# A change to a kernel

A Trainium2 kernel in raw Bass. Each change is traced through the code before it is run; then its result is given, and at the end why.

## The inputs

From the reference program:

~~~python
kernel_name = 'mk_decoder_preln_d4_seqx_r8_9bbc5f'
~~~

The reference program's inputs, by name, type and shape:

~~~text
x: float32 [8, 128, 128]
ctx_2048: float32 [8, 120, 256]
mask_BxS2_if0: int32 [8, 120]
mask_BxS2_ik0: int32 [8, 120]
L0_attn_W_Q: float32 [128, 128]
L0_attn_W_K: float32 [128, 128]
L0_attn_W_V: float32 [128, 128]
L0_attn_W_O: float32 [128, 128]
L0_xattn_W_in: float32 [128, 128]
L0_xattn_b_in: float32 [128]
L0_xattn_g_res: float32 [128]
L0_xattn_g_init: float32 [256]
L0_ffn_gate_w: float32 [128, 8]
L0_ffn_gate_b: float32 [8]
L0_ffn_w1: float32 [8, 128, 512]
L0_ffn_b1: float32 [8, 512]
L0_ffn_w2: float32 [8, 512, 128]
L0_ffn_b2: float32 [8, 128]
L1_attn_ln1_g: float32 [128]
L1_attn_ln1_b: float32 [128]
L1_attn_ln2_g: float32 [128]
L1_attn_ln2_b: float32 [128]
L1_attn_W1: float32 [128, 512]
L1_attn_b1: float32 [512]
L1_attn_W2: float32 [512, 128]
L1_attn_b2: float32 [128]
L1_xattn_b: float32 [1]
L1_ffn_router_w: float32 [8, 128]
L1_ffn_router_b: float32 [8]
L1_ffn_lang_w: float32 [4, 128]
L1_ffn_lang_b: float32 [4]
L1_ffn_w1: float32 [8, 128, 512]
L1_ffn_b1: float32 [8, 512]
L1_ffn_w2: float32 [8, 512, 128]
L1_ffn_b2: float32 [8, 128]
L2_attn_W_in: float32 [128, 512]
L2_attn_conv_w: float32 [4, 256, 256]
L2_attn_conv_b: float32 [256]
L2_attn_W_x: float32 [256, 96]
L2_attn_W_dt: float32 [64, 256]
L2_attn_b_dt: float32 [256]
L2_attn_A_log: float32 [256, 16]
L2_attn_D: float32 [256]
L2_attn_W_out: float32 [256, 128]
L2_xattn_Wq: float32 [128, 1024]
L2_xattn_Wkv: float32 [256, 2048]
L2_xattn_null_kv: float32 [2, 64]
L2_xattn_Wout: float32 [1024, 128]
L2_xattn_ln_scale: float32 [128]
L2_xattn_ln_bias: float32 [128]
L2_ffn_shared_w1: float32 [256, 128]
L2_ffn_shared_w2: float32 [128, 256]
L2_ffn_expert_w1: float32 [8, 256, 128]
L2_ffn_expert_w2: float32 [8, 128, 256]
L2_ffn_router_w: float32 [8, 128]
L2_ffn_ln_gamma: float32 [128]
L2_ffn_ln_beta: float32 [128]
L3_attn_w_qkv: float32 [128, 384]
L3_attn_w_out: float32 [128, 128]
L3_xattn_W_in: float32 [128, 128]
L3_xattn_b_in: float32 [128]
L3_xattn_g_res: float32 [128]
L3_xattn_g_init: float32 [256]
L3_ffn_Wg: float32 [128, 8]
L3_ffn_bg: float32 [8]
L3_ffn_W1: float32 [8, 128, 512]
L3_ffn_b1: float32 [8, 512]
L3_ffn_W2: float32 [8, 512, 128]
L3_ffn_b2: float32 [8, 128]
~~~

## The kernel

This version passes the check below. Parts that the changes do not touch are left out, as marked.

~~~python
from contextlib import ExitStack
import numpy as np
import concourse.bass as bass
from concourse import mybir
F32 = mybir.dt.float32
F32R = mybir.dt.float32r
BF16 = mybir.dt.bfloat16
I32 = mybir.dt.int32
U16 = mybir.dt.uint16
ACT = mybir.ActivationFunctionType
ALU = mybir.AluOpType
AX = mybir.AxisListType
P = 128
B, S, D = 8, 128, 128
TOK = B * S
M, CTX = 120, 256
LN_EPS = 1e-5
HALF = 512
DEPOOL_EPS = 0.001
NEG = -1e30
PT0, OB, MB = 4, 6, 7
Q_SCALE = float(1.0 / np.sqrt(8.0))
def spin(k, pe, bank, n):
    for _ in range(n):
        pe.matmul(k.ps[:, bank, 0:P], k.ident, k.ident, start=True, stop=True)
class Signal:
    def __init__(self, sem):
        self.sem, self.total = sem, 0
# ... lines 29 to 32 left out
class Share:
    def __init__(self, sem, base):
        self.sem, self.base = sem, base
    def upto(self, n):
        return self.sem, n + self.base
class Chain:
    def __init__(self, eng, sem):
        self.eng, self.sem, self.base, self.n = eng, sem, 0, 0
        self.i, self.per = None, 0
# ... lines 42 to 65 left out
class Norm:
    def __init__(self, k, src=None, again=False, eps=LN_EPS, own=""):
        self.k, self.src, self.again, self.eps = k, k.x if src is None else src, again, eps
        self.var_ready = k.sig[own + "var_ready"].take(2)
        self.rstd_ready = k.sig[own + "rstd_ready"].take(2)
        self.xn_ready = k.sig[own + "xn_ready"].take(B)
# ... lines 72 to 106 left out
class Turn:
    def __init__(self, k, norm, banks=(PT0, PT0 + 1), scale=1.0, bias=0.0, padded=None, own=""):
        self.k, self.norm, self.banks = k, norm, banks
        self.scale, self.bias, self.padded = scale, bias, padded
        self.turned = k.sig[own + "x_turned"].take(2)
        self.xT_ready = k.sig[own + "xnT_ready"].take(2)
    def tensor_half(self, pe, h, bank=None, n=0):
        k = self.k
        for b in range(4 * h, 4 * h + 4):
            spin(k, pe, bank, n)
            pe.wait_ge(*self.norm.xn_ready.upto(b + 1))
            t = pe.transpose(k.ps[:, self.banks[h], b % 4 * P:(b % 4 + 1) * P], k.xn[:, b, :], k.ident)
        t.then_inc(self.turned.sem, 1)
    def tensor(self, pe):
        for h in range(2):
            self.tensor_half(pe, h)
    def scalar_half(self, act, h):
        k = self.k
        act.wait_ge(*self.turned.upto(h + 1))
        src, dst = k.ps[:, self.banks[h], :], k.xnT[:, h * HALF:(h + 1) * HALF]
        if self.padded is not None:
            src, dst = src.rearrange("p (b t) -> p b t", t=P), self.padded[:, 4 * h:4 * h + 4, 3:3 + P]
        act.activation(dst, src, ACT.Identity, scale=self.scale, bias=self.bias).then_inc(self.xT_ready.sem, 1)
    def scalar(self, act):
        for h in range(2):
# ... lines 132 to 140 stand in the diff
        self.hp = self.H // 2
        self.T = M if kind == "context" else S
        self.proj = kind in ("rope", "packed")
        self.v = k.ctx.rearrange("t (b n) -> t b n", b=B)[:, :, P:CTX] if kind == "context" else k.v_tok if self.proj else k.xn
        self.q_all = k.q_all if self.proj else k.xnT
        self.k_all = k.k_all if self.proj else k.ctxT[:, 0, :] if kind == "context" else k.xnT
        sig = k.sig
        n = self.STEPS
        self.clear = sig["at_clear"].take(1)
        self.vb_ready = sig["at_vb_ready"].take(B)
        self.kv_ready = sig["at_kv_ready"].take(B)
        self.s_done = sig["sa_s_done"].take(n)
        self.max_ready = sig["sa_max_ready"].take(n)
        self.p_ready = sig["sa_p_ready"].take(n)
        self.pt_done = sig["sa_pt_done"].take(n)
        self.pT_ready = sig["sa_pT_ready"].take(n)
        self.av_done = sig["sa_av_done"].take(n)
        self.o_ready = sig["sa_o_ready"].take(B)
        self.back_done = sig["sa_back_done"].take(B)
        self.on_ready = sig["sa_on_ready"].take(B)
        self.res_done = sig["sa_res_done"].take(B)
        if self.proj:
            self.ot_done = sig["sa_ot_done"].take(B)
            self.oT_ready = sig["at_oT_ready"].take(B)
            self.y_done = sig["sa_y_done"].take(B)
            self.v_ready = sig["at_v_ready"].take(2)
            self.vp_done = sig["at_vp_done"].take(2)
            self.qk_done = sig["at_qk_done"].take(8 if kind == "rope" else 4)
            self.turned_qk = sig["at_turned_qk"].take(4)
            self.q_ready = sig["at_q_ready"].take(2 if kind == "packed" else 0)
    def tensor(self, pe, tail=None):
        k = self.k
        if self.kind == "rope":
# ... lines 174 to 180 stand in the diff
            pe.wait_ge(*self.turned_qk.upto(4))
            self.setup.tensor_rows(pe)
        self.scores(pe, 1)
        if self.setup:
            spin(k, pe, PT0, 5)
# ... lines 186 to 192 stand in the diff
            if s == 1 and self.kind == "context":
                spin(k, pe, OB, 8)
            if projects:
                self.project_half(pe, 1)
            elif s + 2 < self.STEPS:
                self.scores(pe, s + 2)
            if s < self.STEPS:
                self.turn_weights(pe, s)
            if s == 0 and self.setup:
                self.setup.tensor_plug(pe)
            if 1 <= s <= self.STEPS:
                self.times_v(pe, s - 1)
            if projects:
                self.scores(pe, s + 2)
            if s == second:
                self.turn.tensor_half(pe, 1)
            if self.kind == "packed" and s >= self.STEPS:
                spin(k, pe, 2, 3)
# ... lines 211 to 219 left out
    def project(self, pe):
# ... lines 221 to 223 left out
        for h in range(2):
            if h:
                self.turn.tensor_half(pe, 1)
                pe.wait_ge(*self.setup.idxT_ready.upto(1))
            spin(k, pe, 6 if h else 5, 2)
            pe.wait_ge(*self.turn.xT_ready.upto(h + 1))
            for j, w in enumerate(k.l0_qk):
                pe.matmul(k.ps[:, 4 * h + j, :], w, k.xnT[:, h * HALF:(h + 1) * HALF], start=True, stop=True)\
# ... lines 232 to 234 left out
    def project_v(self, pe):
        k = self.k
        pe.wait_ge(*self.turned_qk.upto(2))
        for b in range(B):
            m = pe.matmul(k.ps[:, 2 + b // 4, b % 4 * P:(b % 4 + 1) * P], k.xnT[:, b * P:(b + 1) * P], k.l0_wvT,
# ... lines 240 to 242 left out
    def project_half(self, pe, h):
        k = self.k
        at = slice(h * HALF, (h + 1) * HALF)
        q_bank, k_bank, v_bank = (0, 1, MB) if h else (2, 3, OB)
        pe.wait_ge(*self.turn.xT_ready.upto(h + 1))
        if h:
            pe.wait_ge(*self.p_ready.upto(3))
        for w, bank in zip(k.l3_qk, (q_bank, k_bank)):
            pe.matmul(k.ps[:, bank, :], w, k.xnT[:, at], start=True, stop=True).then_inc(self.qk_done.sem, 1)
        for b in range(4 * h, 4 * h + 4):
            m = pe.matmul(k.ps[:, v_bank, b % 4 * P:(b % 4 + 1) * P], k.xnT[:, b * P:(b + 1) * P], k.l3_wv,
                          start=True, stop=True)
        m.then_inc(self.vp_done.sem, 1)
    def scores(self, pe, s):
# ... lines 257 to 264 left out
        if s == 4 and self.kind == "packed":
# ... lines 266 to 269 left out
        mask = self.kind != "packed"
        for o in out if mask else ():
            if self.kind == "context":
# ... lines 273 to 282 left out
    def turn_weights(self, pe, s):
# ... lines 284 to 287 left out
        for j in range(self.hp):
            t = pe.transpose(k.ps[0:self.T, PT0 + j // 4, j % 4 * P:(j % 4 + 1) * P], k.pair[s % 2][:, j, 0:self.T], k.ident)
        t.then_inc(self.pt_done.sem, 1)
    def times_v(self, pe, s):
# ... lines 292 to 294 left out
        if i == 0:
# ... lines 296 to 302 left out
            else:
                pe.wait_ge(*self.turn.xT_ready.upto(1))
# ... lines 305 to 309 left out
        for j, g, slot in order:
            m = pe.matmul(k.ps[32 * g:32 * g + 32, OB, i * P:(i + 1) * P], k.v_block[b % 2][0:self.T, i * self.hp + j, :],
                          k.pT[s % 2][0:self.T, j, :], start=slot == 0, stop=slot == last)
        m.then_inc(self.av_done.sem, 1)
    def back(self, pe, b):
# ... lines 315 to 318 left out
        else:
            pe.wait_ge(*self.turn.xT_ready.upto(2))
# ... lines 321 to 325 left out
        for i in range(2):
            t = pe.transpose(k.ps[:, MB, i * P:(i + 1) * P], k.o_aug[:, i * P:(i + 1) * P], k.ident)
        t.then_inc(self.back_done.sem, 1)
    def turn_outputs(self, pe, b):
# ... lines 330 to 333 left out
        pe.transpose(k.ps[:, MB, 2 * P:3 * P], k.o_tok, k.ident).then_inc(self.ot_done.sem, 1)
    def project_outputs(self, pe, b):
        k = self.k
        pe.wait_ge(*self.oT_ready.upto(b + 1))
        pe.matmul(k.ps[:, MB, 3 * P:4 * P], k.oT, k.l0_woT if self.kind == "rope" else k.l3_wo, start=True, stop=True)\
            .then_inc(self.y_done.sem, 1)
    def first_parts(self, dve):
        k = self.k
        if self.kind == "packed":
# ... lines 343 to 345 left out
        else:
            dve.wait_ge(*self.turn.xT_ready.upto(1))
        self.query_key_parts(dve, k.dchain, 0)
        self.key_blocks(dve, 0)
    def vector(self, dve, after, tail=None):
# ... lines 351 to 366 left out
        behind = 0 if self.kind == "packed" else 2
        for s in range(self.STEPS + (5 if self.kind == "packed" else late)):
            projects = self.kind == "packed" and s == 2
# ... lines 370 to 383 left out
            if s == {"rope": None, "packed": 0}.get(self.kind, 1):
                self.norm.normal(dve, 1)
# ... lines 386 to 389 left out
            if s % 2 == 0 and s >= late + behind:
                b = (s - late - behind) // 2
                dve.wait_ge(*self.res_done.upto(b + 1))
                token_stats(k, dve, src, (b,))
            if s == late + 6 + behind:
                after.variance(dve, 0)
            if s == late + {"packed": 7, "rope": 10}.get(self.kind, 9):
                after.normal(dve, 0)
        if behind:
# ... lines 399 to 405 left out
    def keys(self, dve, h):
        k = self.k
        four = lambda v: v.rearrange("p (b t) -> p b t", t=S)
# ... lines 409 to 437 left out
    def turned_weights(self, dve, s):
# ... lines 439 to 443 left out
        dve.tensor_copy(k.pT[s % 2][0:self.T, :, :].rearrange("t h q -> t (h q)")[:, 0:n],
                        k.ps[0:self.T, PT0:PT0 + 2, :].rearrange("t u n -> t (u n)")[:, 0:n]).then_inc(self.pT_ready.sem, 1)
    def outputs_normal(self, dve, b):
# ... lines 447 to 450 left out
        v = k.ps[:, MB, 0:2 * P].rearrange("q (h w) -> q h w", w=2 * self.dh)
# ... lines 452 to 455 left out
    def residual(self, dve, b):
        k = self.k
        base, dst = (k.xn, k.r) if self.kind == "self" else (k.x, k.x)
        if self.proj:
            dve.wait_ge(*self.y_done.upto(b + 1))
            src = k.ps[:, MB, 3 * P:4 * P]
# ... lines 462 to 465 left out
    def pool(self, pool, after, first, then=None):
        k, c = self.k, self.k.pchain
        if self.kind != "rope":
            pool.wait_ge(*self.turn.xT_ready.upto(1))
        if self.kind == "packed":
            pool.wait_ge(*self.behind.o_done.upto(self.behind.items))
# ... lines 472 to 482 left out
        if self.kind == "packed":
# ... lines 484 to 494 left out
        else:
            self.query_key_parts(pool, c, 1)
            self.key_blocks(pool, 1)
            self.norm.power(pool, 1)
# ... lines 499 to 514 left out
    def query_key_parts(self, eng, c, b):
# ... lines 516 to 518 left out
        if b == 4:
            eng.wait_ge(*self.turn.xT_ready.upto(2))
            if self.kind == "packed":
# ... lines 522 to 537 left out
    def values_of(self, pool, b):
# ... lines 539 to 541 left out
        if b == 4 and self.kind == "packed":
# ... lines 543 to 551 left out
    def scalar(self, act, tail=None):
        if self.kind == "rope":
            self.setup.scalar_index(act)
            self.turn.scalar_half(act, 1)
# ... lines 556 to 560 left out
        for s in range(2, self.STEPS + 4):
            if s < self.STEPS:
                self.weights(act, s)
            if s == {"rope": None, "packed": 2}.get(self.kind, 3):
                self.turn.scalar_half(act, 1)
            if s == 3 and self.kind == "packed":
# ... lines 567 to 575 left out
    def values(self, act, h):
        k = self.k
        bank = (OB, MB)[h] if self.kind == "packed" else 2 + h
# ... lines 579 to 597 left out
    def outputs(self, act, b):
        k = self.k
        act.wait_ge(*self.av_done.upto(2 * b + 2))
        if b:
            act.wait_ge(*self.back_done.upto(b))
        act.activation(k.o_aug, k.ps[:, OB, 0:2 * P], ACT.Copy).then_inc(self.o_ready.sem, 1)
    def outputs_turned(self, act, b):
        k = self.k
        act.wait_ge(*self.ot_done.upto(b + 1))
        if b:
            act.wait_ge(*self.y_done.upto(b))
        act.activation(k.oT, k.ps[:, MB, 2 * P:3 * P], ACT.Copy).then_inc(self.oT_ready.sem, 1)
class Experts:
    def __init__(self, k, norm, turn, kind):
        self.k, self.norm, self.turn, self.kind = k, norm, turn, kind
        self.nf = 2 if kind == "bit" else 4
# ... lines 614 to 620 stand in the diff
            first = ["shared", 0, 1, 2] if kind == "bit" else [0, 1]
            split = 3 if kind == "bit" else 6
            self.order = [(e, h) for h in range(2) for e in first] + [(e, h) for e in range(first[-1] + 1, split) for h in range(2)] + \
                [(e, h) for h in range(2) for e in range(split, 8)]
        self.items = len(self.order)
        self.last = [max(n for n, it in enumerate(self.order) if it[1] == h) for h in range(2)]
        self.second_at = {"bit": 3, "dense": 0, "gelu": 1, "gate": 1}.get(kind, 0)
        sig = k.sig
        self.h_done = sig["ff_h_done"].take(self.items * self.nf)
        self.h_ready = sig["ff_h_ready"].take(self.items * self.nf)
        self.singles = 4 if kind == "gate" else 1
        self.o_done = sig["ff_o_done"].take(self.items + self.singles - 1)
        self.acc_done = sig["ff_acc_done"].take(self.items + self.singles - 1)
# ... lines 634 to 645 left out
        if self.b2:
# ... lines 647 to 649 left out
            self.b2_done = sig["ff_b2_done"].take(1)
        if self.across:
            crossing = sum(e in self.across for e, _ in self.order)
            self.high_ready = sig["su_idx_ready_or_ff_high_ready"].take(2 * crossing)
            self.low_ready = sig["su_edges_ready_or_ff_low_ready"].take(2 * crossing)
            self.w2_split = [sig[("su_pick_ready_or_ff_w2_split0", "su_plug_ready_or_ff_w2_split1")[p]].take(sum(e % 2 == p for e in self.across)) for p in range(2)]
# ... lines 656 to 659 left out
        if kind in ("gelu", "gate", "bit"):
            self.l_ready = sig["ff_l_ready"].take(1 if kind == "gate" else 2)
            self.e_ready = sig["ff_e_ready"].take(1 if kind == "gate" else 2)
    def index(self, e, h):
        return self.order.index((e, h))
    def bank(self, n, j):
        return (4 + n % 2, 0, 1, 2)[j] if self.singles == 4 and n == self.items - 1 else 4 + n % 2
    def last_of(self, e):
        return max(self.index(e, h) for h in range(2))
    def crosses(self, n):
        return n < self.items and self.order[n][0] in self.across
    def place(self, n):
        return sum(self.crosses(m) for m in range(n))
    def sync(self, sp, w1, w2, before=()):
        for other in before:
            sp.wait_ge(*other.o_done.upto(other.items))
        if self.kind == "dense":
            self.load_w1(sp, w1, 1)
            self.load_w2(sp, w2, 1)
            return
        for e in range(2):
            self.load_w1(sp, w1[e], e)
            self.load_w2(sp, w2[e], e)
# ... lines 683 to 688 stand in the diff
            self.load_w1(sp, w1[e], e)
            if e - 2 in self.across:
                sp.wait_ge(*self.w2_split[e % 2].upto((e - 2) // 2))
            else:
                sp.wait_ge(*self.o_done.upto(self.last_of(e - 2) + 1))
            self.load_w2(sp, w2[e], e)
            if e >= 4 and self.across:
                for n in {4: (8, 9), 5: (10, 11), 6: (12,), 7: (14,)}[e]:
                    self.spread_gate(sp, n)
    def store_gates(self, sp):
        k = self.k
        sp.wait_ge(*self.wT_ready.upto(1))
        sp.dma_start(k.gate_rows[self.kind].rearrange("e t s -> t e s"), k.wT_small).then_inc(self.gates_stored.sem, 16)
        sp.wait_ge(*self.gates_stored.upto(16))
    def spread_gate(self, sp, n):
# ... lines 704 to 706 left out
        if i >= 4:
            before = [m for m in range(self.items) if self.crosses(m)][i - 4]
            sp.wait_ge(*self.acc_done.upto(before + 1))
        row = k.gate_rows[self.kind][e, 4 * h:4 * h + 4, :].rearrange("t s -> (t s)")
# ... lines 711 to 715 left out
    def tensor(self, pe, tail=None, beside=None):
# ... lines 717 to 721 left out
        for n in range(self.items):
            if n == self.second_at:
                self.turn.tensor_half(pe, 1)
                if self.kind in ("bit", "gate"):
# ... lines 726 to 730 left out
                if self.kind == "gelu":
# ... lines 732 to 734 left out
            if n + 1 < self.items:
                self.layer1(pe, n + 1)
                if n == self.second_at and self.kind in ("relu", "gate"):
# ... lines 738 to 742 left out
            if self.across and n == 2:
                self.turn_weights(pe)
            if self.across and n == 13:
# ... lines 746 to 748 left out
            elif self.kind != "dense" and not (self.kind in ("bit", "gate") and n == self.second_at):
                self.layer2(pe, n)
            if self.b2 and not self.across and n == 2:
# ... lines 752 to 754 left out
    def route_logits(self, pe, h):
        k = self.k
        R = {"gelu": 12}.get(self.kind, 8)
        bank = 2 + h if self.kind == "bit" else 6
        pe.wait_ge(*self.turn.xT_ready.upto(h + 1))
        for t in range(4 * h, 4 * h + 4):
            m = pe.matmul(k.ps[:, bank, 16 * t:16 * t + R], k.xnT[:, t * P:(t + 1) * P], k.router[self.kind],
# ... lines 762 to 767 left out
    def biases(self, pe):
# ... lines 769 to 774 left out
        m.then_inc(self.b2_done.sem, 1)
# ... lines 776 to 794 left out
    def layer2(self, pe, n):
        k = self.k
        e, h = self.order[n]
        if n >= 2:
            pe.wait_ge(*self.acc_done.upto(n - 1))
        if self.kind == "dense":
            pe.wait_ge(*self.turn.xT_ready.upto(h + 1))
# ... lines 802 to 809 left out
        for j in range(4):
            if self.across and n == self.items - 1 and j == 2:
# ... lines 812 to 817 left out
            if j == 3 or n == self.items - 1 and self.singles == 4:
                m.then_inc(self.o_done.sem, 1)
    def layer2_across(self, pe, n):
        k = self.k
        p, i = self.order[n][0] % 2, self.place(n)
        pe.wait_ge(*self.acc_done.upto(n - 1))
# ... lines 824 to 840 left out
    def residual(self, pe, n, j):
        k = self.k
        at = self.order[n][1] * HALF + j * P
        pe.matmul(k.ps[:, 4 + n % 2, j * P:(j + 1) * P], k.xnT[:, at:at + P], k.ident, start=True, stop=False)
    def scalar(self, act, rates=None, beside=None):
        k = self.k
        for n in range(self.items):
            if n == self.second_at + 1:
                self.turn.scalar_half(act, 1)
                if self.kind == "gelu":
# ... lines 851 to 853 left out
            if n == 3 and self.kind == "gelu":
# ... lines 855 to 863 left out
            if n == 2 and self.kind == "gate":
# ... lines 865 to 868 left out
    def exponentials(self, act, r, arg):
        act.wait_ge(*self.l_ready.upto(r + 1))
        act.activation(arg[:, :, :], arg[:, :, :], ACT.Exp, scale=-1.0 if self.kind == "gate" else 1.0)\
# ... lines 872 to 888 left out
    def vector_start(self, dve, split_first=True):
# ... lines 890 to 894 left out
        self.norm.normal(dve, 1)
# ... lines 896 to 900 left out
    def split_x(self, dve, h):
        dve.wait_ge(*self.turn.xT_ready.upto(h + 1))
        self.split(dve, self.k.dchain, self.k.xnT, self.x_high, self.x_low, h * HALF).then_inc(self.x_split.sem, 1)
    def vector(self, dve, after=None, done=None, last=None):
# ... lines 905 to 908 left out
        for n in range(self.items):
# ... lines 910 to 913 left out
            if self.across and n in self.last:
# ... lines 915 to 925 left out
            for e in self.across:
                if n == self.last_of(e - 2):
                    self.split_w2(dve, c, e)
            if self.b2 and n == 3:
                dve.wait_ge(*self.b2_done.upto(1))
                dve.wait_ge(*self.acc_done.upto(4))
# ... lines 932 to 934 left out
            if after is not None and n in self.last:
                h = self.last.index(n)
                dve.wait_ge(*self.acc_done.upto(n + 1))
# ... lines 938 to 954 left out
        before = [m for m in range(n) if self.crosses(m)]
# ... lines 956 to 966 left out
    def add_across(self, dve, n):
# ... lines 968 to 973 left out
        last = not any(self.crosses(m) and self.order[m][1] == h for m in range(n + 1, self.items))
        dve.tensor_tensor(total if first else k.gated, k.ps[:, 4 + n % 2, :], k.gate_wide[i % 4], ALU.mult)\
            .then_inc(self.acc_done.sem, 1)
        dve.wait_ge(*self.acc_done.upto(n + 1))
        if not first:
            ins = dve.tensor_tensor(total, total, k.gated, ALU.add)
# ... lines 980 to 999 left out
    def add(self, dve, n, acc):
# ... lines 1001 to 1003 left out
        if n:
            dve.wait_ge(*self.acc_done.upto(n))
# ... lines 1006 to 1011 left out
        else:
            for j in range(4):
                t = 4 * h + j
                single = n == self.items - 1 and self.singles == 4
# ... lines 1016 to 1020 left out
                if single and j < 3:
                    ins.then_inc(self.acc_done.sem, 1)
        ins.then_inc(self.acc_done.sem, 1)
    def route(self, dve):
# ... lines 1025 to 1032 left out
        if self.kind == "gate":
# ... lines 1034 to 1040 left out
        if self.kind == "gelu":
# ... lines 1042 to 1062 left out
        if self.kind == "relu":
# ... lines 1064 to 1099 left out
class Depool:
    def __init__(self, k, norm, turn, w_inT, setup=None):
        self.k, self.norm, self.turn, self.w_inT, self.setup = k, norm, turn, w_inT, setup
        self.banks = (2, 3) if setup else (1, PT0 + 1)
        self.y_done = k.sig["dp_y_done"].take(2)
# ... lines 1105 to 1114 left out
    def tensor_half(self, pe, h):
        k = self.k
        pe.wait_ge(*self.turn.xT_ready.upto(h + 1))
        for b in range(4 * h, 4 * h + 4):
            m = pe.matmul(k.ps[:, self.banks[h], b % 4 * P:(b % 4 + 1) * P], k.xnT[:, b * P:(b + 1) * P], self.w_inT,
# ... lines 1120 to 1126 left out
class AfterNorm:
    def __init__(self, k, gain, bias, eps=LN_EPS):
        self.k, self.gain, self.bias, self.eps = k, gain, bias, eps
        self.var_ready = k.sig["other_var_ready"].take(2)
        self.rstd_ready = k.sig["other_rstd_ready"].take(2)
        self.bias_in = k.sig["an_bias_in"].take(1)
# ... lines 1133 to 1161 left out
class Mamba:
    N, K, C = 16, 4, 2
    ASIDE, LEAD = (5, 9, 13, 19, 27, 31), 5
    def __init__(self, k, norm, turn):
        self.k, self.norm, self.turn = k, norm, turn
# ... lines 1167 to 1214 left out
    def tensor(self, pe, beside):
# ... lines 1216 to 1232 left out
        spin(k, pe, 7, 3)
        self.steps_of(pe, 1)
        pe.wait_ge(*self.bc_ready.upto(2))
        for s in range(2):
            pe.wait_ge(*self.delta_ready.upto(3))
            self.spread_b(pe, s)
            spin(k, pe, 5, 4 if s else 0)
            pe.wait_ge(*self.delta_ready.upto(4))
            self.spread_c(pe, s)
            spin(k, pe, 5, 5 if s else 3)
# ... lines 1243 to 1265 left out
    def tensor_win(self, pe):
        k = self.k
        k.arrived(pe, "mamba")
        for c in range(2):
            t = pe.transpose(k.ps[:, PT0 + 1, c * P:(c + 1) * P], k.mb_win[:, c * P:(c + 1) * P], k.ident)
        t.then_inc(self.win_turned.sem, 1)
    def tensor_taps(self, pe):
        k = self.k
        for j in range(2):
            for c in range(2):
                m = pe.matmul(k.ps[:, (MB, PT0)[j], :].rearrange("p (a o) -> p a o", a=2), k.mb_winT[:, c, :],
# ... lines 1277 to 1279 left out
    def scalar_win(self, act):
        k = self.k
        act.wait_ge(*self.win_turned.upto(1))
        act.activation(k.mb_winT, k.ps[:, PT0 + 1, 0:2 * P].rearrange("p (c d) -> p c d", c=2), ACT.Copy)\
            .then_inc(self.winT_ready.sem, 1)
    def scalar_taps(self, act):
        k = self.k
        act.wait_ge(*self.taps_done.upto(2))
        for j in range(2):
            act.activation(k.mb_taps[:, 2 * j:2 * j + 2, :], k.ps[:, (MB, PT0)[j], :].rearrange("p (a o) -> p a o", a=2), ACT.Copy)\
# ... lines 1290 to 1306 left out
    def pad_rest(self, dve, h):
        k, t = self.k, self.turn
# ... lines 1309 to 1312 left out
    def pool_split(self, pool, ffn):
        k = self.k
        taps, win = k.mb_taps, k.mb_win[:, 2 * P:4 * P]
        pool.wait_ge(*self.norm.xn_ready.upto(4))
        pool.wait_ge(*ffn.h_done.upto(ffn.items * ffn.nf))
# ... lines 1318 to 1320 left out
        pool.wait_ge(*ffn.o_done.upto(ffn.items - 1))
# ... lines 1322 to 1431 left out
    def gates(self, act, h):
        k = self.k
        for c in range(2):
            act.wait_ge(*self.in_done.upto(2 * h + c + 1))
            act.activation(k.gate[:, c, h * HALF:(h + 1) * HALF], k.ps[:, 6 - 2 * c + h, :], ACT.Silu)                .then_inc(self.gate_ready.sem, 1)
# ... lines 1437 to 1449 left out
    def decay(self, act, s):
        k, c = self.k, s // self.N
        act.activation(k.dA[s % 2][:, :, 1:S], k.delta[:, c, :].rearrange("p (b t) -> p b t", t=S)[:, :, 1:S],
# ... lines 1453 to 1459 left out
    def last_of(self, c):
        return self.k.s[c][:, :].rearrange("p (b t) -> p b t", t=S)[:, :, S - 1]
    def vector(self, dve, after, beside):
# ... lines 1463 to 1492 left out
        self.gated(dve)
# ... lines 1494 to 1515 left out
    def gated(self, dve):
# ... lines 1517 to 1521 left out
        for b in range(B):
# ... lines 1523 to 1525 left out
            t = dve.scalar_tensor_tensor(k.yg[:, 1, at], k.ps[:, 4 + b // 4, b % 4 * P:(b % 4 + 1) * P],
                                         k.s_last[:, 1, b:b + 1], k.gate[:, 1, at], ALU.add, ALU.mult)
            if b % 4 == 3:
                t.then_inc(self.yg_ready.sem, 1)
    def pool(self, pool):
# ... lines 1531 to 1535 left out
        pool.wait_ge(*self.norm.xn_ready.upto(B))
# ... lines 1537 to 1540 left out
        for s in range(self.steps):
# ... lines 1542 to 1553 left out
            if s == self.N + 1:
                pool.wait_ge(*self.y_read.upto(2))
                v = k.yg[:, 0, :].rearrange("p (b t) -> p b t", t=S)
                k.pchain.step(pool.tensor_tensor(v, v, bcast(k.s_last[:, 0, :], 2, S), ALU.add))
            if s == self.N + 3:
                pool.wait_ge(*self.gate_ready.upto(4))
                k.pchain.settle()
                pool.tensor_tensor(k.yg[:, 0, :], k.yg[:, 0, :], k.gate[:, 0, :], ALU.mult).then_inc(self.yg_ready.sem, 1)
# ... lines 1562 to 1566 left out
class WideCross:
# ... lines 1568 to 1571 left out
    KEYS0, VALUES0 = (2, 3), (OB, PT0 + 1)
    def __init__(self, k, norm, turn):
        self.k, self.norm, self.turn = k, norm, turn
        sig = k.sig
        n = self.STEPS
        self.clear = sig["wc_clear"].take(1)
        self.split = sig["su_raw_used_or_wc_split"].take(2)
        self.q_done = sig["wc_q_done"].take(n)
        self.k_done = sig["wc_k_done"].take(n)
        self.v_done = sig["wc_v_done"].take(n)
        self.q_ready = sig["wc_q_ready"].take(n)
        self.k_ready = sig["wc_k_ready"].take(n)
        self.v_ready = sig["wc_v_ready"].take(n)
        self.s_done = sig["wc_s_done"].take(n)
        self.max_ready = sig["wc_max_ready"].take(n)
        self.p_ready = sig["wc_p_ready"].take(n)
        self.rec_ready = sig["wc_rec_ready"].take(self.SUMMED)
        self.pn_ready = sig["wc_pn_ready"].take(self.SUMMED)
        self.scaled_ready = sig["su_idxT_ready_or_wc_scaled"].take(n - self.SUMMED)
        self.pt_done = sig["wc_pt_done"].take(n)
        self.pT_ready = sig["wc_pT_ready"].take(n)
        self.av_done = sig["wc_av_done"].take(n)
        self.o_ready = sig["wc_o_ready"].take(n)
        self.y_done = sig["wc_y_done"].take(B)
        self.y_ready = sig["wc_y_ready"].take(B)
    def sync(self, sp, null_v):
        k = self.k
        sp.wait_ge(*self.turn.xT_ready.upto(2))
        sp.dma_start(k.wv[M:M + 1, :].rearrange("o (h d) -> o h d", h=self.H), bcast(null_v, 1, self.H))\
            .then_inc(k.loads["null_v"], 16)
    def pool(self, pool, norm, after):
        k = self.k
        pool.wait_ge(*self.turn.xT_ready.upto(2))
# ... lines 1605 to 1608 left out
        norm.pool_bias(pool)
# ... lines 1610 to 1613 left out
        norm.power(pool, 0)
        after.power(pool, 0)
    def tensor(self, pe, turn, ffn):
        k = self.k
        self.turn.tensor_half(pe, 0)
        self.first_keys(pe, 3)
        self.turn.tensor_half(pe, 1)
        pe.wait_ge(*self.turn.xT_ready.upto(1))
# ... lines 1622 to 1624 left out
        for s in range(-2, self.STEPS + 2):
# ... lines 1626 to 1661 left out
            if s == 14:
                pe.wait_ge(*self.p_ready.upto(self.STEPS))
                turn.tensor_half(pe, 0)
# ... lines 1665 to 1675 left out
    def queries(self, pe, s):
        k = self.k
        b, v = s // 2, s % 2
        if b == B // 2:
            pe.wait_ge(*self.turn.xT_ready.upto(2))
# ... lines 1681 to 1688 left out
        for j in range(4):
            c = 4 * v + j
            m = pe.matmul(k.ps[:, self.SHARED, j * P:(j + 1) * P], k.wq[:, c * P:(c + 1) * P], k.xnT[:, b * P:(b + 1) * P],
# ... lines 1692 to 1700 left out
    def project_values(self, pe, s, bank):
        k = self.k
        b, v = s // 2, s % 2
        x, w, low = slice(b * M, (b + 1) * M), slice(v * HALF, (v + 1) * HALF), slice(TOK + v * HALF, TOK + (v + 1) * HALF)
# ... lines 1705 to 1722 left out
    def turn_weights(self, pe, s, r):
# ... lines 1724 to 1731 left out
        for j in range(4 * r, 4 * r + 4):
            t = pe.transpose(k.ps[0:self.T, PT0 + r, j % 4 * P:(j % 4 + 1) * P], k.pair[s % 2][:, j, 0:self.T], k.ident)
        if r:
            t.then_inc(self.pt_done.sem, 1)
    def times_v(self, pe, s):
# ... lines 1737 to 1742 left out
        for j in range(4):
            for r in range(2):
                h = 2 * (4 * v + j) + r
                m = pe.matmul(k.ps[64 * r:64 * r + 64, OB, j * P:(j + 1) * P], k.wv[0:self.T, h * self.DH:(h + 1) * self.DH],
# ... lines 1747 to 1758 left out
    def vector(self, dve, norm, after, ffn):
        k = self.k
        self.queries_in(dve, 0)
        for s in range(-2, self.STEPS + 2):
# ... lines 1763 to 1772 left out
            if s >= 4 and s % 2 == 0:
# ... lines 1774 to 1777 left out
                norm.centre(dve, b // 4, (b,))
            if s == 10:
                norm.variance(dve, 0)
            if s == 11:
                norm.add_of(dve, 0, (0, 1))
            if s == 12:
                norm.add_of(dve, 0, (2, 3))
# ... lines 1785 to 1793 left out
        norm.variance(dve, 1)
        norm.centre(dve, 1, (B - 1,))
    def split_context(self, dve):
# ... lines 1797 to 1800 left out
        for high, w in ((k.wide_k_high, slice(0, TOK)), (k.wide_v_high, slice(TOK, 2 * TOK))):
# ... lines 1802 to 1826 left out
    def turned(self, dve, s):
# ... lines 1828 to 1831 left out
        dve.tensor_copy(k.wpT[s % 2][0:self.T, :, :].rearrange("t h q -> t (h q)"),
                        k.ps[0:self.T, PT0:PT0 + 2, :].rearrange("t u n -> t (u n)")).then_inc(self.pT_ready.sem, 1)
# ... lines 1834 to 1837 left out
    def scalar_first(self, act):
        for c in range(3):
            self.keys_in(act, 0, c, self.KEYS0[c % 2])
        self.turn.scalar_half(act, 0)
        self.keys_in(act, 0, 3, self.KEYS0[1])
        self.turn.scalar_half(act, 1)
        self.keys_in(act, 0, 4, self.KEYS0[0])
    def scalar(self, act, turn):
        for s in range(-2, self.STEPS + 2):
# ... lines 1847 to 1860 left out
            if s == 14:
                turn.scalar_half(act, 0)
# ... lines 1863 to 1882 left out
    def outputs(self, act, s):
# ... lines 1884 to 1888 left out
        act.activation(k.woT[:, 4 * v:4 * v + 4, :].rearrange("p c t -> p (c t)"), k.ps[:, OB, :], ACT.Copy)\
# ... lines 1890 to 1898 left out
def constants():
    f = np.float32
    theta = (f(1.0) / f(10000.0) ** (np.arange(0, 8, 2, dtype=f) / f(8))).astype(f)
    angle = np.outer(np.arange(S, dtype=f), theta).astype(f)
# ... lines 1903 to 1912 left out
    off = np.arange(S)[:, None] - np.arange(S)[None, :]
# ... lines 1914 to 1917 left out
class Setup:
    def __init__(self, k):
        self.k = k
        t = lambda name, n: k.sig["su_" + name].take(n)
        self.w_turned = k.sig["su_w_turned_or_mb_low_ready"].take(2)
        self.w_ready = k.sig["su_w_ready_or_gate_in0"].take(2)
        self.flipped = k.sig["su_flipped_or_gate_in2"].take(1)
        self.small_turned = k.sig["su_small_turned_or_mb_split"].take(2)
        self.small_ready = k.sig["su_small_ready_or_gate_in1"].take(2)
        self.idx_ready = k.sig["su_idx_ready_or_ff_high_ready"].take(1)
        self.idx_turned = k.sig["su_idx_turned_or_gate_in3"].take(1)
        self.idxT_ready = k.sig["su_idxT_ready_or_wc_scaled"].take(1)
        self.edges_ready = k.sig["su_edges_ready_or_ff_low_ready"].take(1)
        self.count_done = k.sig["su_count_done_or_gates_stored"].take(1)
        self.edge_ready = t("edge_ready", 1)
        self.plug_done = t("plug_done", 1)
        self.plug_ready = k.sig["su_plug_ready_or_ff_w2_split1"].take(1)
        self.pick_ready = k.sig["su_pick_ready_or_ff_w2_split0"].take(1)
        self.pick_turned = k.sig["su_pick_turned_or_ff_sum_turned"].take(2)
        self.pickT_ready = t("pickT_ready", 2)
        self.ctx_turned = k.sig["other_x_turned"].take(4)
        self.ctxT_ready = k.sig["other_xnT_ready"].take(4)
        self.ms_ready = k.sig["su_ms_ready_or_ff_folded"].take(1)
        self.ctxn_ready = k.sig["other_xn_ready"].take(1)
        self.spread_done = k.sig["su_spread_done_or_mb_spread_kept"].take(2)
        self.patches_ready = k.sig["su_patches_ready_or_mb_driven_aside"].take(2)
        self.pooled_done = t("pooled_done", 2)
        self.raw_ready = k.sig["su_raw_ready_or_mb_aside_in"].take(2)
        self.raw_used = k.sig["su_raw_used_or_wc_split"].take(2)
        self.keyrow = t("keyrow", 1)
    def tensor_first(self, pe):
        k = self.k
        k.arrived(pe, "first")
        spin(k, pe, 5, 7)
# ... lines 1952 to 1974 left out
    def vector_first(self, dve):
# ... lines 1976 to 1987 left out
        c.link(dve.tensor_scalar(k.lens[:, :], k.cum[:, :], 0.0, float(S), ALU.is_lt, ALU.mult))
# ... lines 1989 to 2155 left out
class BitWeights:
    def __init__(self, k):
        self.k = k
        t = lambda name, n: k.sig["bw_" + name].take(n)
        self.scale_ready = t("scale_ready", 1)
        self.rounded = t("rounded", 1)
        self.turned = t("turned", 9)
        self.in_sbuf = t("in_sbuf", 9)
# ... lines 2164 to 2204 left out
class Arena:
    def __init__(self, tensor):
        self.tensor, self.at, self.most = tensor, 0, 0
# ... lines 2208 to 2241 left out
ROUNDED_WORDS = 9 * 256 + 4 * 512 + 32 + 2048
WORK_WORDS = 14848
SHARED_WORDS = 3 * 1024 + 2048 + 2 * 960 + 6144
KEEP_WORDS = 53200 - WORK_WORDS - ROUNDED_WORDS - SHARED_WORDS
PRESETS = 8
def decoder(nc, a, out):
    ctx = ExitStack()
    with ctx:
        k = Kit()
        k.sig = {n: Signal(ctx.enter_context(nc.semaphore(n))) for n in SIGNALS}
        k.loads = {n: ctx.enter_context(nc.semaphore("ld_" + n)) for n in LOADS}
        k.w1_loaded = [Signal(ctx.enter_context(nc.semaphore(f"w1_loaded{p}"))) for p in range(2)]
        k.w2_loaded = [Signal(ctx.enter_context(nc.semaphore(f"w2_loaded{p}"))) for p in range(2)]
# ... lines 2255 to 2261 stand in the diff
        k.pooled_ready = k.sig["su_pooled_ready"].take(1)
        keep = Arena(ctx.enter_context(nc.sbuf_tensor("keep", [P, KEEP_WORDS], F32)))
        with nc.sbuf_tensor("shared", [P, SHARED_WORDS], F32) as plain:
            shared = Arena(plain)
        shared_rounded = Arena(ctx.enter_context(nc.sbuf_tensor("shared_rounded", [P, SHARED_WORDS], F32R)))
        with nc.sbuf_tensor("work", [P, WORK_WORDS], F32) as plain:
            work = Arena(plain)
        work_rounded = Arena(ctx.enter_context(nc.sbuf_tensor("work_rounded", [P, WORK_WORDS], F32R)))
        k.ps = ctx.enter_context(nc.psum_tensor("banks", [P, 8, HALF], F32))
        early = keep.take(3 * P + 6)
        k.ident, k.cosT, k.sinT = (early[:, j * P:(j + 1) * P] for j in range(3))
        k.head_of4, k.head_of2 = early[:, 3 * P:3 * P + 4], early[:, 3 * P + 4:3 * P + 6]
        lower = keep.take(64)
# ... lines 2275 to 2278 left out
        k.xnT = keep.take(TOK)
# ... lines 2280 to 2287 left out
        k.router = {"relu": gates[:, 0, :], "gate": gates[:, 1, :], "gelu": k.routerT[:, 0:12], "bit": k.routerT[:, 12:20]}
# ... lines 2289 to 2292 left out
        k.router_b = {"relu": bias[:, 0:8], "gelu": bias[:, 8:16], "gate": bias[:, 16:24], "bit": bias[:, 28:36]}
# ... lines 2294 to 2298 left out
        blocks = shared.take(3, TOK)
        k.wide_v_high = shared_rounded.take(2, TOK)
        shared_rounded.take(TOK)
        k.b2_blocks = {n: blocks[0:64, j, :] for j, n in enumerate(("relu", "gelu", "gate"))}
# ... lines 2303 to 2325 left out
        k.gate_wide = [beyond[:, 0, :], beyond[:, 1, :], blocks[:, 0, 0:HALF], blocks[:, 0, HALF:TOK]]
# ... lines 2327 to 2332 left out
        k.wide_k_high = rounded.take(2, TOK)
        k.bc_full, k.bc, k.bc_low = parts[:, 0:TOK], parts[64:128, 0:TOK], parts[96:128, 0:TOK]
# ... lines 2335 to 2339 left out
        k.x_parts, k.bit_x_parts = ([v[:, j * TOK:(j + 1) * TOK] for j in range(2)] for v in (k.bit_w1T, parts))
# ... lines 2341 to 2347 left out
        k.q_all, k.k_all, k.v_tok = work.take(TOK), work.take(TOK), work.take(B, D)
# ... lines 2349 to 2353 left out
        k.w_raw = k.terms[0][:, TOK:TOK + 6 * P].rearrange("p (a b) -> p a b", a=6)
# ... lines 2355 to 2361 left out
        k.three = k.pT4[1][:, 2, 0:P // 2].bitcast(BF16)[0:96, :]
        k.pick = k.pooled_raw.rearrange("p b t -> p (b t)")[:, 0:B * M].rearrange("p (b t) -> p b t", b=B)
        k.ctx_n = k.r
        k.pickT, k.patches = k.terms[1][:, 0:TOK], k.terms[1][:, TOK:2 * TOK]
        k.pooled3 = k.pooled_raw
        after_attention = work.at
        k.v_block = [work.take(16, 32) for _ in range(2)]
        k.pT = [work.take(8, P) for _ in range(2)]
        work.rewind(after_attention)
        k.hT = [work.take(4, HALF) for _ in range(2)]
        work.rewind(0)
        k.more, k.same, k.rank, k.wT_route = work.take(B, 8, 8), work.take(B, 8, 8), work.take(B, 8), work.take(P)
        k.bit_up, k.bit_down = work.take(2 * P), work.take(2 * P)
        work_rounded.rewind(work.at)
# ... lines 2376 to 2382 stand in the diff
        k.wpT = [work.take(8, P) for _ in range(2)]
        work.rewind(0)
        work.take(2, TOK)
        runs_at = work.at
        work.rewind(0)
        k.gate, k.u = work.take(2, TOK), work.take(2, TOK)
        k.delta, k.du, k_sC = work.take(2, TOK), work.take(2, TOK), work.take(2, TOK)
        at = work.at
        aside = work.take(2, TOK)
        k.aside = [aside[:, j, :] for j in range(2)]
        s2 = work.take(2, TOK)
        work.rewind(at)
        k.wv = work.take(16 * 64)
        runs = [work.take(7, 4 * (M + 1))]
        work.rewind(2 * TOK)
# ... lines 2398 to 2405 left out
        work_rounded.rewind(8 * TOK)
        k.taps_low, k.win_high, k.win_low = work_rounded.take(4, 2 * P), work_rounded.take(2 * P), work_rounded.take(2 * P)
        k.taps_high = parts[:, TOK:2 * TOK].rearrange("p (n o) -> p n o", n=4)
        k.dA = [k.u[:, c, :].rearrange("p (b t) -> p b t", t=S) for c in range(2)]
# ... lines 2410 to 2412 left out
        k.cb = [k.xnT, k.r[:, :, :].rearrange("p b d -> p (b d)")]
        k.mb_taps = k.mb_conv.rearrange("p n o -> p (n o)")[:, 0:4 * 2 * P].rearrange("p (n o) -> p n o", n=4)
        k.mb_winT = k.p[0][:, 0:2, :]
        k.s_lasts = k.w1[0][:, 0:2 * 16 * B].rearrange("p (c n b) -> p c n b", c=2, b=B)
        k.wT_small = k.wT_route[0:64, :]
        col = lambda name: k.cols[:, COL[name]:COL[name] + 1]
        setup = Setup(k)
        bits = BitWeights(k)
        n0 = Norm(k)
        t0 = Turn(k, n0)
        l0_attn = Attention(k, n0, t0, "rope", setup)
        n1 = Norm(k, again=True)
        t1 = Turn(k, n1, scale=col("g_res0"))
        l0_cross = Depool(k, n1, t1, k.wT[:, 4, :], setup)
        n2 = Norm(k)
        t2 = Turn(k, n2)
# ... lines 2429 to 2435 stand in the diff
        l1_after = AfterNorm(k, k.wide["ln2_g"], k.wide["ln2_b"])
        n6 = Norm(k)
        t6 = Turn(k, n6, (OB, MB), scale=1.0 / np.sqrt(16.0))
        l1_cross = Attention(k, n6, t6, "context")
        n7 = Norm(k)
        t7 = Turn(k, n7, (0, PT0 + 1))
        l1_ffn = Experts(k, n7, t7, "gelu")
        n8 = Norm(k)
        t8 = Turn(k, n8, (OB, MB), padded=k.pad_high)
        l2_mamba = Mamba(k, n8, t8)
        n9 = Norm(k)
        t9 = Turn(k, n9)
        l2_cross = WideCross(k, n9, t9)
        l2_after = AfterNorm(k, k.wide["ln_scale"], k.wide["ln_bias"], eps=1e-6)
# ... lines 2450 to 2453 left out
        t12 = Turn(k, n12, (OB, MB))
        l3_attn = Attention(k, n12, t12, "packed", behind=l2_ffn)
        n13 = Norm(k, again=True)
        t13 = Turn(k, n13, (0, PT0), scale=col("g_res3"))
        l3_cross = Depool(k, n13, t13, k.wT[:, 5, :])
        n14 = Norm(k, own="other_")
        t14 = Turn(k, n14, (0, MB), own="other_")
        l3_ffn = Experts(k, n14, t14, "gate")
        block = ctx.enter_context(nc.Block())
        @block.sync
        def _(sp):
# ... lines 2465 to 2526 left out
            l0_ffn.sync(sp, a["L0_ffn_w1"], a["L0_ffn_w2"])
            l1_dense.sync(sp, a["L1_attn_W1"], a["L1_attn_W2"], before=(l0_ffn,))
# ... lines 2529 to 2536 left out
            sp.wait_ge(*l3_ffn.acc_done.upto(l3_ffn.last[0] + 1))
            sp.dma_start(out[0:4].rearrange("b s d -> s b d"), k.x[:, 0:4, :]).then_inc(stored, 16)
            for b in range(4, B):
                sp.wait_ge(*l3_ffn.acc_done.upto(l3_ffn.last[1] + b - 3))
# ... lines 2541 to 2603 left out
        def _(pe):
# ... lines 2605 to 2614 left out
            spin(k, pe, OB, 10)
            l0_ffn.tensor(pe, tail=lambda pe: t3.tensor_half(pe, 0))
            l1_attn.tensor(pe, tail=lambda pe, j: t4.tensor_half(pe, 0) if j == -1 else None)
            spin(k, pe, 1, 2)
            l2_mamba.tensor_win(pe)
            l1_dense.tensor(pe, beside=lambda pe, n: pe.wait_ge(*l2_mamba.winT_ready.upto(1)) if n < 0 else None)
            pe.wait_ge(*setup.keyrow.upto(1))
            t6.tensor_half(pe, 0)
            l2_mamba.tensor_taps(pe)
            l1_cross.tensor(pe, tail=lambda pe, j: t7.tensor_half(pe, 0) if j == -1 else None)
            spin(k, pe, 1, 3)
            l1_ffn.tensor(pe, tail=lambda pe: t8.tensor_half(pe, 0))
            bits.tensor(pe)
            t8.tensor_half(pe, 1)
            pe.wait_ge(*bits.in_sbuf.upto(9))
            l2_mamba.tensor(pe, l2_cross)
            l2_cross.tensor(pe, t11, l2_ffn)
            l2_ffn.tensor(pe, beside=packed_first)
            l3_attn.tensor(pe, tail=depool_first)
# ... lines 2634 to 2642 stand in the diff
        def dense_sums(dve):
            for h in range(2):
                if h:
                    n6.normal(dve, 0)
                l1_dense.add(dve, h, k.r)
                dve.wait_ge(*l1_dense.acc_done.upto(h + 1))
                token_stats(k, dve, k.r, range(4 * h, 4 * h + 4))
                l1_after.variance(dve, h)
                if h:
                    l1_cross.first_parts(dve)
                l1_after.centre(dve, h)
                if h:
                    l1_cross.maxima(dve, 0)
                l1_after.add(dve, h, n6)
        @block.vector
        def _(dve):
# ... lines 2659 to 2678 left out
            l0_ffn.split_x(dve, 0)
# ... lines 2680 to 2682 left out
            l0_ffn.vector_start(dve, split_first=False)
            bits.vector(dve)
            l0_ffn.vector(dve, n3, done=beside_relu, last=lambda dve: l1_attn.maxima(dve, 0))
            l1_attn.vector(dve, n4, tail=lambda dve, j: l1_dense.split_x(dve, 0) if j == 0 else None)
# ... lines 2687 to 2711 left out
        def _(act):
# ... lines 2713 to 2723 left out
            l0_ffn.scalar(act)
            t3.scalar_half(act, 0)
            l1_attn.scalar(act, tail=lambda act, j: t4.scalar_half(act, 0) if j < 0 else None)
# ... lines 2727 to 2742 left out
        def _(pool):
# ... lines 2744 to 2749 left out
            l0_attn.pool(pool, n1, l0_ffn)
# ... lines 2751 to 2753 left out
            n3.power(pool, 0)
            l1_attn.pool(pool, n4, l1_dense, l1_after.pool_bias)
# ... lines 2756 to 2770 left out
def kernel(**inputs):
    import concourse.bacc as _bacc
    from concourse.bass_utils import run_bass_kernel_spmd as _run
    arrays = {f"in_{name}_dram": np.ascontiguousarray(v) for name, v in inputs.items()}
# ... lines 2775 to 2777 left out
    for name, v in arrays.items():
        args[name[3:-5]] = nc.dram_tensor(name, v.shape, mybir.dt.from_np(v.dtype), kind="ExternalInput").ap()
    out = nc.dram_tensor("out_0_dram", (B, S, D), F32, kind="ExternalOutput").ap()
    decoder(nc, args, out)
    return _run(nc, [arrays], core_ids=[0]).results[0]["out_0_dram"]
~~~

## The check

Each version is built for the chip and then run in the instruction-level simulator with its race detector on. The run must end, and the outputs must be finite and agree with the reference within bounds. A version can fail by a data race, a semaphore race, a deadlock, NaN or inf, wrong values, a read of memory that it has not written, or a refusal by the build. The simulator fills memory that was never written with NaN and refuses most reads of bytes that still belong to an earlier tile.

## Change 1, to the kernel above

~~~diff
--- before.py
+++ after.py
@@ -132,9 +132,9 @@
             self.scalar_half(act, h)
 class Attention:
     STEPS = 2 * B
-    def __init__(self, k, norm, turn, kind, setup=None, behind=None):
+    def __init__(self, k, norm, turn, kind, setup=None, behind=None, mixture=None):
         self.k, self.norm, self.turn, self.kind = k, norm, turn, kind
-        self.setup, self.behind = setup, behind
+        self.setup, self.behind, self.mixture = setup, behind, mixture
         self.H = 8 if kind == "context" else 16
         self.dh = D // self.H
         self.per = self.H // 4
@@ -174,7 +174,8 @@
             self.project(pe)
             k.arrived(pe, "masks")
         if self.kind == "self":
-            spin(k, pe, MB, 1)
+            pe.wait_ge(*self.mixture.acc_done.upto(self.mixture.items - 1))
+            spin(k, pe, PT0, 1)
         self.scores(pe, 0)
         if self.setup:
             self.project_v(pe)
@@ -186,7 +187,7 @@
             self.setup.tensor_counts(pe)
             spin(k, pe, PT0, 4)
         if self.kind != "rope":
-            spin(k, pe, *{"self": (MB, 8), "context": (OB, 6), "packed": (MB, 16)}[self.kind])
+            spin(k, pe, *{"self": (PT0, 8), "context": (OB, 6), "packed": (MB, 16)}[self.kind])
         second = {"rope": None, "packed": 1}.get(self.kind, 2)
         for s in range(self.STEPS + 4):
             projects = self.kind == "packed" and s == 2
@@ -614,7 +615,7 @@
         self.func = {"gelu": ACT.Gelu, "bit": ACT.Silu}.get(kind, ACT.Relu)
         self.routed = kind != "dense"
         self.b2 = kind in ("relu", "gelu", "gate")
-        self.across = range(2, 7) if kind in ("gelu", "gate") else ()
+        self.across = range(2, 7) if kind in ("relu", "gelu", "gate") else ()
         if kind == "dense":
             self.order = [(1, 0), (1, 1)]
         else:
@@ -683,6 +684,8 @@
         for e in range(2, 8):
             if e == 4 and self.across:
                 self.store_gates(sp)
+                if self.kind == "relu":
+                    sp.wait_ge(*self.b2_done.upto(1))
                 for n in range(4, 8):
                     self.spread_gate(sp, n)
             sp.wait_ge(*self.w1_split[e % 2].upto(e // 2))
@@ -2255,7 +2258,7 @@
         k.gates_stored = k.sig["su_count_done_or_gates_stored"]
         k.gate_in = [k.sig[n] for n in ("su_w_ready_or_gate_in0", "su_small_ready_or_gate_in1",
                                         "su_flipped_or_gate_in2", "su_idx_turned_or_gate_in3")]
-        k.gate_rows = {n: nc.dram_tensor(n + "_gate_rows", (8, B, S), F32).ap() for n in ("gelu", "gate")}
+        k.gate_rows = {n: nc.dram_tensor(n + "_gate_rows", (8, B, S), F32).ap() for n in ("relu", "gelu", "gate")}
         preset = ctx.enter_context(nc.semaphore("preset"))
         stored = ctx.enter_context(nc.semaphore("stored"))
         chains = [ctx.enter_context(nc.semaphore(n)) for n in ("vector_chain", "scalar_chain", "pool_chain")]
@@ -2376,7 +2379,7 @@
         k.h_high = [work_rounded.take(4, HALF) for _ in range(2)]
         k.h_low = [work_rounded.take(2, HALF) for _ in range(3)]
         assert work_rounded.at <= after_attention, (work_rounded.at, after_attention)
-        k.gated = k.xnT[:, 0:HALF]
+        k.gated = k.xnT[:, HALF:TOK]
         k.sum_wide = k.r[:, :, :].rearrange("p b d -> p (b d)")
         work.rewind(at)
         k.qT, k.woT = work.take(8, P), work.take(8, P)
@@ -2429,7 +2432,7 @@
         l0_ffn = Experts(k, n2, t2, "relu")
         n3 = Norm(k)
         t3 = Turn(k, n3, (OB, MB))
-        l1_attn = Attention(k, n3, t3, "self")
+        l1_attn = Attention(k, n3, t3, "self", mixture=l0_ffn)
         n4 = Norm(k, src=k.r)
         t4 = Turn(k, n4, (0, PT0 + 1), scale=col("ln1_g"), bias=col("ln1_b"))
         l1_dense = Experts(k, n4, t4, "dense")
@@ -2634,9 +2637,9 @@
             spin(k, pe, 2, 6)
             l3_ffn.tensor(pe, beside=depool_second)
         def beside_relu(dve, n):
-            if n == 6:
+            if n == 11:
                 setup.vector_mask(dve)
-            if n == 8:
+            if n == 12:
                 setup.vector_mask_parts(dve)
             if n == 14:
                 l1_attn.first_parts(dve)
~~~

### Trace

1. The hunks in order.
 - `Attention.__init__` gains `mixture`.
 - `Attention.tensor`, kind self: adds a PE wait on `mixture.acc_done.upto(items - 1)`, and one spin moves from bank MB (7) to PT0 (4).
 - The 8 later spins of kind self also move from bank 7 to bank 4.
 - `Experts.across` becomes `range(2, 7)` for relu as well.
 - `Experts.sync`: relu waits on `b2_done` before spreading gates for items 4 to 7.
 - `gate_rows` gains a DRAM tensor "relu" of (8, 8, 128) F32.
 - `k.gated` moves from xnT columns 0:512 to 512:1024, for all three across kinds.
 - `l1_attn` gets `mixture=l0_ffn`.
 - `beside_relu`: the mask work moves from items 6 and 8 to 11 and 12.

2. Order of relu items. With `first = [0, 1]` and `split = 6` the list is 0:(0,0), 1:(1,0), 2:(0,1), 3:(1,1), 4:(2,0), 5:(2,1), 6:(3,0), 7:(3,1), 8:(4,0), 9:(4,1), 10:(5,0), 11:(5,1), 12:(6,0), 13:(7,0), 14:(6,1), 15:(7,1). So items = 16 and last = [13, 15]. Crossing items are 4 to 12 and 14, ten in all. The schedule in `sync`, `{4: (8, 9), 5: (10, 11), 6: (12,), 7: (14,)}`, plus `range(4, 8)`, names exactly those ten. Relu has the same order as gelu, so the counts fit.

3. Do the gate rows destroy live relu data? `gate_wide[i % 4]` for i = 2, 3 is `blocks[:, 0, 0:HALF]` and `blocks[:, 0, HALF:TOK]`. The relu second-layer bias block is `blocks[0:64, 0, :]`, the same bytes. `biases` reads it on PE and ends in `m.then_inc(self.b2_done.sem, 1)`. A full `spread_gate` of items 6 and 7 without order would race that read. The added `sp.wait_ge(*self.b2_done.upto(1))` stands before the loop, and gelu and gate blocks are indices 1 and 2. Engine-attached increments fire on completion, as the Trainium skill's PSUM page states, so the matmul has read its operand. Closed.

4. Can that wait hang? SP reaches e == 4 after loading experts 0 to 3. Those loads depend on `w1_split` and on `o_done.upto(last_of(e - 2) + 1)`: for e = 2 that is 3, for e = 3 it is 4. DVE waits for `b2_done` at n == 3, so the bias matmul must be issued before item 3's DVE work ends. Nothing on that path needs gates for item 4. The call of `biases` for across kinds is in omitted lines, but the DVE wait is common to gelu. No cycle shows.

5. Reuse of gate slots: i = 4 is item 8, with `before` = item 4, waiting acc_done 5. `add_across` reads `k.gate_wide[i % 4]` and increments acc_done in that very multiply. i = 9 is item 14, `before` = item 9 (place 5), acc_done 10, slot 1. Reads finish before each overwrite.

6. `k.gated` in the second half of xnT. Who else touches columns 512:1024? In relu, `second_at` is 0, so `t2` fills the half at item 0 or 1; readers are `route_logits` for h = 1 and `split_x(1)`. The first `gated` write is item 6, the second crossing item of half 0. By then gates derived from those logits have been stored and spread. The first half must be left alone near the end: `t3.scalar_half(act, 0)` writes xnT[:, 0:512] while DVE still adds item 14. With the former place that would clash; with the new one it does not.

7. When is the second half overwritten by t3? `scalar_half(act, 1)` needs `turned` 2, which needs xn_ready 5 to 8, produced after the last add and normalisation on DVE. The `gated` read of item 14 precedes. For gelu, t8 writes `padded`, and its logits of half 1 are read before item 6. For gate, t14's second half is routed before item 6, and depool's read of the older xnT precedes t14. The move holds for the three kinds.

8. The spins. Does bank 4 hold a live result? `bank(n)` is 4 + n % 2; item 14 sits in bank 4 and item 15 in bank 5. PE waits acc_done 15, which is item 14's read. Its multiply reads `k.ps[:, 4, :]` and increments on completion. Then bank 4 is free for 1 and 8 spins. `turn_weights` writes banks 4 and 5 later, behind p_ready, which follows DVE's maxima. Bank 7 is no longer disturbed, where the last sum may stand. The bank of the turned sum is in omitted lines.

9. Can acc_done 15 hang? DVE needs layer 2 of item 14, which PE issued earlier, gated by acc_done 13. The `first_parts` hook at n == 14 waits xT_ready 1, fed by the PE tail, which is issued inside `l0_ffn.tensor`, before the new wait. The hook is called `done`; whether it comes after the add is in omitted lines. Even if it came before the add, the tail precedes the new wait; a hang would need another wait for item 14 ahead of the tail, and the print does not show one.

10. Memory of the split hidden values. `h_high` and `h_low` take 4096 + 3072 words starting near word 1728 of work, to about 8896. `first_parts` and Pool's `query_key_parts` write in `rounded`, not in work. Both wait for xT_ready 1, so for the PE transposes of t3's half 0. If that tail stands behind `layer2_across` of item 14, PE has finished reading: matmuls complete in order by the TensorE page. The exact position is not printed.

11. `sum_wide` is `k.r`, also `ctx_n`. The context normalisation belongs to setup; l1_attn fills k.r only in `residual`. The slots `beyond` are in omitted lines, as is whether context data sits there.

12. Semaphores: `gate_in`, `w2_split`, `high_ready`, `gates_stored` alias setup's. `Setup(k)` is built before the Experts, so the bases add up: w_ready takes 2 first, then the relu share, then gelu. Setup's index and plug steps end in l0_attn, whose results l0 depool consumes before relu. `gate_rows` "relu" has its own DRAM and name, so the lookup by kind succeeds.

13. The mask steps run on DVE at items 11 and 12; `keyrow` is waited on only before t6. Later is still early enough.

14. Weighing: the aliases that printed lines expose (block 0, xnT half, bank 7) are each closed by a changed line. The riskiest new access is the gate spread over `blocks[:, 0]`, closed by the wait on `b2_done`. Left open are `beyond` and scratch overlap at the attention handover. The forecast is a pass, with a data race the next likeliest.

Verdict before the run: it passes the check (chance of passing: 66 in 100).

### Result

The version passed the check. It also gave the right result on a Trainium2 chip.

## Why change 1 passed

A near version failed with a data race:

~~~text
PsumBankConflict: PSUM bank conflict (core 0): DVE READ(banks) and the earlier PE WRITE(banks) both use PSUM bank 7, partitions 0-31, and nothing orders them: the earlier instruction is PE instruction #980 and engine DVE is only synchronized with PE instructions through #971.
Prior Instruction I-1662 :  PE Matmult out=[dt.float32@banks_set+3584:[[4096, 128], [1, 128]]] in=[dt.float32@keep_set:[[18736, 128], [1, 128]], dt.float32@keep_set:[[18736, 128], [1, 128]]] start_tensor_calc=True stop_tensor_calc=True tile_size=(128, 128) tile_position=(0, 0) 
[cut]
~~~

From that version to this one:

~~~diff
--- before.py
+++ after.py
@@ -133,7 +133,7 @@
 class Attention:
     STEPS = 2 * B
-    def __init__(self, k, norm, turn, kind, setup=None, behind=None):
+    def __init__(self, k, norm, turn, kind, setup=None, behind=None, mixture=None):
         self.k, self.norm, self.turn, self.kind = k, norm, turn, kind
-        self.setup, self.behind = setup, behind
+        self.setup, self.behind, self.mixture = setup, behind, mixture
         self.H = 8 if kind == "context" else 16
         self.dh = D // self.H
@@ -175,5 +175,6 @@
             k.arrived(pe, "masks")
         if self.kind == "self":
-            spin(k, pe, MB, 1)
+            pe.wait_ge(*self.mixture.acc_done.upto(self.mixture.items - 1))
+            spin(k, pe, PT0, 1)
         self.scores(pe, 0)
         if self.setup:
@@ -187,5 +188,5 @@
             spin(k, pe, PT0, 4)
         if self.kind != "rope":
-            spin(k, pe, *{"self": (MB, 8), "context": (OB, 6), "packed": (MB, 16)}[self.kind])
+            spin(k, pe, *{"self": (PT0, 8), "context": (OB, 6), "packed": (MB, 16)}[self.kind])
         second = {"rope": None, "packed": 1}.get(self.kind, 2)
         for s in range(self.STEPS + 4):
@@ -2432,5 +2433,5 @@
         n3 = Norm(k)
         t3 = Turn(k, n3, (OB, MB))
-        l1_attn = Attention(k, n3, t3, "self")
+        l1_attn = Attention(k, n3, t3, "self", mixture=l0_ffn)
         n4 = Norm(k, src=k.r)
         t4 = Turn(k, n4, (0, PT0 + 1), scale=col("ln1_g"), bias=col("ln1_b"))
~~~

The weak place is the handover from the relu experts to `l1_attn` on PE. In the near version the warm-up matmuls of `spin(k, pe, MB, 1)` and of the later spin, whose entry for kind self is `(MB, 8)`, write bank 7. The message names a PE Matmult with both operands in `keep_set` and 128 columns, output at offset 3584 = 7 * 512. That fits `pe.matmul(k.ps[:, bank, 0:P], k.ident, k.ident, ...)`. A DVE read of bank 7 follows, and DVE is ordered only after PE #971, while the writer is #980. The reader is likely the relu sum that is turned back through bank 7 when `across` holds; those lines are left out.

Two things change here. The spins go to `PT0`, bank 4, so PE puts no warm-up write into bank 7. Bank 4 held item 14's result, because `add_across` reads a crossing item from bank 4 + n % 2. The line `pe.wait_ge(*self.mixture.acc_done.upto(self.mixture.items - 1))` waits for 15, and in `add_across` the multiply that reads bank 4 carries that increment, provided that item 14 is added there. Item 15 uses bank 5, which the spins leave alone.

The rule comes from the message and from the Trainium skill's PSUM page: two engines on one bank and quadrant need an order between them, whichever bytes they touch.

The trace in hindsight. The forecast was right. Step 8 decided it: bank 4 is free after acc_done 15, and bank 7 gets no spin.

Step 10's numbers hold: `h_high` is 2 * 4 * 512 = 4096 words and `h_low` is 3 * 2 * 512 = 3072. The printed takes after `work.rewind(0)` add up to 512 + 512 + 64 + 128 + 256 + 256 = 1728, where `work_rounded.rewind(work.at)` puts the start, so the end is word 8896.

Steps 4, 8, 9, 10 and 11 rested in part on left-out lines: where `biases` is called, the bank of the turned sum, the place of `done` and of the tail, and `beyond`. The pass settles these for the simulator, and the chip run gave the right result. Step 12's claim about setup's semaphores was argued from construction order, with the waits unprinted.

To carry over. When an expert mixture starts to use a further PSUM bank for its closing sums, check the filler matmuls of the next layer on PE: each must target a bank whose last reader PE has waited for.
